# A change to a kernel

A Trainium2 kernel in raw Bass. Each change is traced through the code before it is run; then its result is given, and at the end why.

## The inputs

The reference program's inputs, by name, type and shape:

~~~text
x: float32 [12500, 128]
src: int32 [212500]
dst: int32 [212500]
edge_weight: float32 [212500]
L0_gnn_W1: float32 [128, 64]
L0_gnn_a_src1: float32 [64]
L0_gnn_a_dst1: float32 [64]
L0_gnn_b1: float32 [64]
L0_gnn_W2: float32 [64, 128]
L0_gnn_a_src2: float32 [128]
L0_gnn_a_dst2: float32 [128]
L0_gnn_b2: float32 [128]
L1_gnn_Wq: float32 [128, 128]
L1_gnn_bq: float32 [128]
L1_gnn_Wk: float32 [128, 128]
L1_gnn_bk: float32 [128]
L1_gnn_Wv: float32 [128, 128]
L1_gnn_bv: float32 [128]
L1_gnn_Wskip: float32 [128, 128]
L1_gnn_bskip: float32 [128]
L1_gnn_Wo: float32 [128, 128]
L1_gnn_bo: float32 [128]
L1_gnn_g1: float32 [128]
L1_gnn_b1: float32 [128]
L1_gnn_Wf1: float32 [128, 512]
L1_gnn_bf1: float32 [512]
L1_gnn_Wf2: float32 [512, 128]
L1_gnn_bf2: float32 [128]
L1_gnn_g2: float32 [128]
L1_gnn_b2: float32 [128]
L2_gnn_Wm: float32 [257, 128]
L2_gnn_bm: float32 [128]
L2_gnn_W1: float32 [256, 128]
L2_gnn_b1: float32 [128]
L2_gnn_W2: float32 [128, 128]
L2_gnn_b2: float32 [128]
~~~

## The kernel

This version passes the check below. Parts that the changes do not touch are left out, as marked.

~~~python
import concourse.bass as bass
from concourse import mybir
from contextlib import ExitStack
P = 128
G = 16
GE = G * P
SLOTS = 3
QUAD = 4
QUADS = G // QUAD
NT = 125
BANK = 512
BIG = 1e30
C_IN = 128
HID = 64
ROW1 = HID + 2
# ... lines 16 to 19 left out
EPS_SM = 1e-16
# ... lines 21 to 27 left out
    parts = [
        ("ident", np.eye(P)),
        ("iota", np.broadcast_to(p, (P, P))),
        ("ones", np.ones((P, P))),
        ("head_of_row", p[:, None] % HEADS == np.arange(HEADS)[None, :]),
        ("chunk_of_row", p[:, None] // HEADS == np.arange(G)[None, :]),
# ... lines 34 to 42 left out
def build(nc, t, out):
    fp32, i32 = mybir.dt.float32, mybir.dt.int32
    ALU, ACT, AX = mybir.AluOpType, mybir.ActivationFunctionType, mybir.AxisListType
    DVE_ONLY, SP_ONLY = (mybir.EngineType.DVE,), (mybir.EngineType.SP,)
    ds = bass.ds
    N = t["x"].shape[0]
# ... lines 49 to 51 left out
    NW = N + P
    assert NG >= 2 * SLOTS
    _, CONST = constants()
# ... lines 55 to 71 left out
    def dram(name, shape, dt=fp32):
        return nc.dram_tensor(name, shape, dt, kind="Internal").ap()
    def sbuf(ctx, name, shape, dt=fp32):
        return ctx.enter_context(nc.sbuf_tensor(f"{name}_{ctx.number}", list(shape), dt))
    def psum(ctx, name, shape):
        return ctx.enter_context(nc.psum_tensor(f"{name}_{ctx.number}", list(shape), fp32))
    def sem(ctx, name):
        ctx.semaphores.append(nc.alloc_semaphore(f"{name}_{ctx.number}"))
        return ctx.semaphores[-1]
    def wait(eng, semaphore, value):
        if not isinstance(value, int) or value > 0:
            eng.wait_ge(semaphore, value)
    def wait_apart(eng, semaphore, value, past):
        if not isinstance(value, int):
            value = eng.to_reg(value)
        eng.wait_ge(*past)
        wait(eng, semaphore, value)
    def spread(ap, *dims):
        return bass.AP(ap.tensor, ap.offset, [list(ap.ap[0]), *[list(d) for d in dims]])
    def over_partitions(ap, n):
        return bass.AP(ap.tensor, ap.offset, [[0, n], *[list(d) for d in ap.ap]])
# ... lines 93 to 101 left out
    def turns_loop(eng, turns, body):
        body(0)
        if turns > 2:
            with eng.Fori(1, turns - 1) as i:
                body(i)
        if turns > 1:
            body(turns - 1)
    class Chain:
        def __init__(self, eng, semaphore, past=None):
            self.eng, self.semaphore, self.per_turn, self.past = eng, semaphore, 0, past
        def turn(self, i):
            self.i, self.at = i, 0
        def note(self, instruction):
            self.at += 1
            if isinstance(self.i, int) and self.i == 0:
                self.per_turn = self.at
            instruction.then_inc(self.semaphore, 1)
        def settle(self, apart=False):
            if apart:
                wait_apart(self.eng, self.semaphore, self.i * self.per_turn + self.at, self.past)
            else:
                self.eng.wait_ge(self.semaphore, self.i * self.per_turn + self.at)
        def link(self, instruction, apart=False):
            self.note(instruction)
            self.settle(apart)
# ... lines 127 to 136 left out
    table1 = dram("table1", (N, ROW1))
    x1 = dram("x1", (N, C_IN))
    x2 = dram("x2", (N, C_IN))
    x3 = dram("x3", (N, C_IN))
# ... lines 141 to 151 left out
    acc = sbuf(whole, "acc", [P, 2, NW])
    def const(name, rows=P, cols=None):
        at, n = CONST[name]
        return consts[0:rows, at:at + (cols or n)]
    ident, iota, ones = const("ident"), const("iota"), const("ones")
    def turns_of(S):
        assert N % (NT * S) == 0
        return N // (NT * S)
    def halves_of(S):
        return range(0, (S + 1) // 2), range((S + 1) // 2, S)
    def parts_loop(eng, turns, part):
        def turn(i):
            part((i, 0), None if isinstance(i, int) and i == 0 else (i - 1, 1))
            part((i, 1), (i, 0))
        turn(0)
        turn(1)
        with eng.Fori(2, turns - 1) as i:
            turn(i)
        turn(turns - 1)
        part(None, (turns - 1, 1))
    def parts_ahead_loop(eng, turns, part):
        def turn(i):
            last = isinstance(i, int) and i == turns - 1
            part((i, 1), (i, 0), None if isinstance(i, int) and i == 0 else (i - 1, 1))
            part(None if last else (i + 1, 0), (i, 1), (i, 0))
# ... lines 177 to 183 left out
    def node_rows(table, b):
        return table[ds(b * NT, NT), :]
# ... lines 186 to 199 left out
    def gat_weights(ctx, w, a_src, a_dst, k_in, k_out):
        return dict(
            w=sbuf(ctx, "w", [k_in, k_out]), w_T=sbuf(ctx, "w_T", [k_out, k_in]),
            a=sbuf(ctx, "a", [k_out, 2]), w_T_ps=psum(ctx, "w_T_ps", [k_out, k_in]),
            wa_ps=psum(ctx, "wa_ps", [k_in, 2]), to_dst=sbuf(ctx, "to_dst", [k_in, P]),
            to_src=sbuf(ctx, "to_src", [k_in, k_out + 1]), loads=((w, a_src, a_dst)))
    WIDE = 4
    TURN = WIDE * NT
    assert N % TURN == 0
    def turn_rows(table, i):
        return table[i * TURN:(i + 1) * TURN, :].rearrange("(p s) c -> p s c", s=WIDE)
    def of_tile(columns, s):
        return columns[:, s:TURN:WIDE]
    def prepare_and_first():
        TURNS = N // TURN
        TILES = NCH // P
        GROUPS = [range(a, min(a + WIDE, TILES)) for a in range(0, TILES, WIDE)]
        UNITS = [(group, part) for group in range(len(GROUPS)) for part in range(3)]
# ... lines 218 to 220 left out
        with Phase() as ctx:
            W = dict(w=sbuf(ctx, "w", [C_IN, HID]), w_T=sbuf(ctx, "w_T", [HID, C_IN]), a=sbuf(ctx, "a", [HID, 2]),
                     to_dst=sbuf(ctx, "to_dst", [C_IN, P]), to_src=sbuf(ctx, "to_src", [C_IN, HID + 1]))
# ... lines 224 to 230 left out
            h_T = [sbuf(ctx, f"h_T{n}", [C_IN, TURN]) for n in range(2)]
# ... lines 232 to 242 left out
            turned = [psum(ctx, f"turned{n}", [P, BANK]) for n in range(2)]
            rows_ps = [psum(ctx, f"rows_ps{n}", [P, BANK]) for n in range(2)]
            dst_ps = [psum(ctx, f"dst_ps{n}", [P, BANK]) for n in range(2)]
            unit_ps = [psum(ctx, f"unit_ps{n}", [P, BANK]) for n in range(2)]
            products_of = lambda n: rows_ps[n][0:NT, 0:WIDE * (HID + 1)].rearrange("p (s c) -> p s c", s=WIDE)
            w_T_ps, wa_ps = dst_ps[0][0:HID, 0:C_IN], dst_ps[1][:, 0:2]
            consts_in, weights_in, pads_set = (sem(ctx, n) for n in ("consts_in", "weights_in", "pads_set"))
            w_turned, w_T_copied, wa_ready, weights_ready = (
                sem(ctx, n) for n in ("w_turned", "w_T_copied", "wa_ready", "weights_ready"))
            x_in = [sem(ctx, f"x_in{n}") for n in range(3)]
            rows_stored = [sem(ctx, f"rows_stored{n}") for n in range(2)]
            stats_ready, var_ready, std_ready, rstd_ready, y_ready, h_T_turned, h_T_ready, products, rows_ready = (
# ... lines 255 to 257 left out
            steps, group_ready, unit_turned, unit_ready, edges_stored, rest_stored = (
                sem(ctx, n) for n in ("steps", "group_ready", "unit_turned", "unit_ready", "edges_stored", "rest_stored"))
# ... lines 260 to 264 left out
            with nc.Block() as block:
                @block.sync
                def _(sp):
# ... lines 268 to 271 left out
                    def load_x(i):
                        sp.dma_start(x[i % 3][:], turn_rows(t["x"], i)).then_inc(x_in[i % 3], 16)
# ... lines 274 to 320 left out
                def _(dve):
# ... lines 322 to 347 left out
                    def link(instruction):
                        done[0] += 1
                        instruction.then_inc(steps, 1)
                        dve.wait_ge(steps, done[0])
                    def structure(n):
# ... lines 353 to 356 left out
                        first = spread(dst[:, a:a + 1, 1:2], [P + 2, b - a], [0, P])
# ... lines 358 to 366 left out
                        nc.vector.tensor_reduce(whole_c[:, a:b], start[:, a:b, :], axis=AX.X, op=ALU.min).then_inc(group_ready, 1)
                    def unit_out(u):
                        n, part = UNITS[u]
# ... lines 370 to 373 left out
                    for i in range(TURNS + 1):
                        if i < TURNS:
                            statistics(i)
                        if i == 0:
                            dve.wait_ge(w_turned, 1)
                            nc.vector.tensor_copy(W["w_T"][:], w_T_ps).then_inc(w_T_copied, 1)
                        if i in group_of_turn:
                            structure(group_of_turn[i])
                        if i == 0:
                            dve.wait_ge(wa_ready, 1)
                            nc.vector.tensor_copy(W["to_src"][:, 0:HID], W["w"][:])
                            nc.vector.tensor_copy(W["to_src"][:, HID:HID + 1], wa_ps[:, 0:1])
                            nc.vector.tensor_copy(W["to_dst"][:], spread(wa_ps[:, 1:2], [0, P])).then_inc(weights_ready, 1)
# ... lines 387 to 391 left out
                def _(act):
                    def root(i):
                        act.wait_ge(var_ready, i + 1)
                        nc.scalar.activation(std[i % 2][:], mean_var[i % 2][:, :, 1], ACT.Sqrt, bias=eps[:]).then_inc(std_ready, 1)
                    def relu(i):
                        act.wait_ge(h_T_turned, i + 1)
                        wait(act, products, i - 1)
                        nc.scalar.activation(h_T[i % 2][:], turned[i % 2][:, 0:TURN], ACT.Relu).then_inc(h_T_ready, 1)
                    def copy_products(i):
                        act.wait_ge(products, i + 1)
                        wait(act, rows_stored[i % 2], 16 * (i // 2))
                        nc.scalar.activation(rows[i % 2][:, :, 0:HID + 1], products_of(i % 2), ACT.Copy)
                        nc.scalar.activation(acc[:, 1, i * TURN:(i + 1) * TURN], dst_ps[i % 2][:, 0:TURN], ACT.Copy).then_inc(rows_ready, 1)
# ... lines 405 to 412 left out
                    def store_unit(u):
                        n, part = UNITS[u]
                        cols = slice(GROUPS[n].start * P, GROUPS[n].stop * P)
                        act.wait_ge(unit_ready, u + 1)
                        nc.scalar.dma_start((src_idx, dst_local, last_local)[part][:, cols], (idx_out, *loc_out)[part][:, cols]
                                            ).then_inc(edges_stored, 16)
                    for i in range(TURNS + 2):
                        if i < TURNS:
                            root(i)
                        if 1 <= i <= TURNS:
                            relu(i - 1)
                        if i >= 2:
                            copy_products(i - 2)
# ... lines 426 to 430 left out
                def _(pe):
                    pe.wait_ge(consts_in, 16)
                    pe.wait_ge(weights_in, 48)
                    nc.tensor.transpose(w_T_ps, W["w"][:], ident).then_inc(w_turned, 1)
                    pe.wait_ge(w_T_copied, 1)
                    nc.tensor.matmul(wa_ps, W["w_T"][:], W["a"][:], start=True, stop=True).then_inc(wa_ready, 1)
                    pe.wait_ge(weights_ready, 1)
                    def turn_y(i):
                        pe.wait_ge(y_ready, i + 1)
                        wait(pe, h_T_ready, i - 1)
                        for s in range(WIDE):
                            last = nc.tensor.transpose(of_tile(turned[i % 2], s), y[i % 2][:, s, :], ident[0:NT, 0:NT])
                        last.then_inc(h_T_turned, 1)
                    def multiply(i):
                        pe.wait_ge(h_T_ready, i + 1)
                        wait(pe, rows_ready, i - 1)
                        for s in range(WIDE):
                            nc.tensor.matmul(products_of(i % 2)[:, s, :], of_tile(h_T[i % 2], s), W["to_src"][:], start=True, stop=True)
                        nc.tensor.matmul(dst_ps[i % 2][:, 0:TURN], W["to_dst"][:], h_T[i % 2][:], start=True, stop=True).then_inc(products, 1)
                    def turn_unit(u):
                        n, part = UNITS[u]
                        pe.wait_ge(group_ready, n + 1)
                        wait(pe, unit_ready, u - 1)
                        for k, c in enumerate(GROUPS[n]):
                            last = nc.tensor.transpose(unit_ps[u % 2][:, k * P:(k + 1) * P], turn_in[part][:, c, :], ident)
                        last.then_inc(unit_turned, 1)
                    for i in range(TURNS + 1):
                        if i < TURNS:
                            turn_y(i)
                        if i:
                            multiply(i - 1)
# ... lines 462 to 584 stand in the diff
        return spread(ap, [1, HD], [HD, HEADS])
    def load_by_dim(load, to, ap, n):
        for d in range(HD):
            load(to[d * HEADS:(d + 1) * HEADS, :], bass.AP(ap.tensor, ap.offset + d * n, [[HD * n, HEADS], [1, n]]))
    class Rows:
        def __init__(self, ctx, name, eps):
            buffers = lambda n, *shape: [sbuf(ctx, f"{name}_{n}{m}", list(shape)) for m in range(2)]
            self.eps = eps
            self.stats = buffers("stats", NT, WIDE, 6)
            self.mean_var = buffers("mean_var", NT, WIDE, 2)
            self.std, self.rstd, self.shift = (buffers(n, NT, WIDE) for n in ("std", "rstd", "shift"))
# ... lines 596 to 605 left out
        def root(self, act, n):
            act.wait_ge(self.var_ready, n + 1)
            nc.scalar.activation(self.std[n % 2][:], self.mean_var[n % 2][:, :, 1], ACT.Sqrt, bias=self.eps[:]).then_inc(self.std_ready, 1)
        def factors(self, dve, n, shift=True):
            dve.wait_ge(self.std_ready, n + 1)
            nc.vector.reciprocal(self.rstd[n % 2][:], self.std[n % 2][:]).then_inc(self.rstd_ready, 1)
            dve.wait_ge(self.rstd_ready, n + 1)
            if shift:
                nc.vector.scalar_tensor_tensor(self.shift[n % 2][:], self.mean_var[n % 2][:, :, 0], -1.0, self.rstd[n % 2][:],
                                               ALU.mult, ALU.mult).then_inc(self.shift_ready, 1)
        def act_scale(self, act, n, to, rows, kind=ACT.Identity):
            act.wait_ge(self.shift_ready, n + 1)
            for s in range(WIDE):
                last = nc.scalar.activation(to[:, s, :], rows[:, s, :], kind,
                                            bias=self.shift[n % 2][:, s:s + 1], scale=self.rstd[n % 2][:, s:s + 1])
            return last
    def nodes_third():
        TURNS = N // TURN
        QKV = 3 * C_IN
        with Phase() as ctx:
            w_gat = sbuf(ctx, "w_gat", [ROW1, C_IN + 1])
            bias = sbuf(ctx, "bias", [NT, C_IN])
# ... lines 628 to 632 left out
            buffers = lambda name, n, *shape: [sbuf(ctx, f"{name}{m}", list(shape)) for m in range(n)]
            rden = buffers("rden", 2, NT, WIDE)
            x, xn = (buffers(n, 3, NT, WIDE, C_IN) for n in ("x", "xn"))
            y, q = (buffers(n, 2, NT, WIDE, C_IN) for n in ("y", "q"))
            kv = buffers("kv", 2, NT, WIDE, 2 * C_IN)
            h_T = buffers("h_T", 2, C_IN, TURN)
            norm = Rows(ctx, "norm", eps)
            conv_ps = psum(ctx, "conv_ps", [P, 2, BANK])
            h_T_ps = psum(ctx, "h_T_ps", [P, BANK])
# ... lines 642 to 646 left out
            weights_in, gat_in, gat_set, gat_ready, weights_ready = (
                sem(ctx, n) for n in ("weights_in", "gat_in", "gat_set", "gat_ready", "weights_ready"))
            x_in, x_stored = ([sem(ctx, f"{n}{m}") for m in range(3)] for n in ("x_in", "x_stored"))
            h_stored, q_stored, kv_stored = ([sem(ctx, f"{n}{m}") for m in range(2)] for n in ("h_stored", "q_stored", "kv_stored"))
            (convolved, den_ready, rden_ready, x_shifted, xn_ready, y_ready, turned, h_ready, q_projected, kv_projected, q_copied, q_ready,
             kv_ready) = (sem(ctx, n) for n in ("convolved", "den_ready", "rden_ready", "x_shifted", "xn_ready", "y_ready",
                                                "turned", "h_ready", "q_projected", "kv_projected", "q_copied", "q_ready", "kv_ready"))
            LOADS = 6
            cols = lambda n: slice(n * TURN, (n + 1) * TURN)
            there = lambda n: 0 <= n < TURNS
            with nc.Block() as block:
                @block.sync
                def _(sp):
                    def load_x(n):
                        sp.dma_start(x[n % 3][:], turn_rows(t["x"], n)).then_inc(x_in[n % 3], 16)
                    sp.wait_ge(gat_set, 1)
                    sp.dma_start(w_gat[0:HID, 0:C_IN], t["L0_gnn_W2"]).then_inc(gat_in, 16)
                    sp.dma_start(bias[:], over_partitions(t["L0_gnn_b2"], NT)).then_inc(gat_in, 16)
                    load_x(0)
                    load = lambda to, ap: sp.dma_start(to, ap).then_inc(weights_in, 16)
# ... lines 667 to 674 left out
                    for k in range(-1, TURNS + 1):
                        if there(k + 1):
                            sp.wait_ge(xn_ready, k + 2)
                            sp.dma_start(turn_rows(x1, k + 1), xn[(k + 1) % 3][:]).then_inc(x_stored[(k + 1) % 3], 16)
# ... lines 679 to 751 left out
                def _(act):
# ... lines 753 to 756 left out
                    def copy_h(n):
                        act.wait_ge(turned, n + 1)
                        wait(act, q_projected, n - 1)
                        wait(act, h_stored[n % 2], 16 * (n // 2))
                        nc.scalar.activation(h_T[n % 2][:], h_T_ps[:, 0:TURN], ACT.Copy).then_inc(h_ready, 1)
# ... lines 762 to 922 left out
    def pool_gathers(pool, begun, idx_in, used, per_group, table, idx, rows, parts=1):
# ... lines 924 to 943 left out
        _, values = nc.values_load_multi_w_load_instructions(
            base[0:1, ds(c, n)], engines=engines, min_val=0, max_val=N,
            skip_runtime_bounds_check_because="a dst, or N for padding")
# ... lines 947 to 967 left out
            first, steps = sem(ctx, "first"), sem(ctx, "steps")
# ... lines 969 to 991 left out
                def _(pool):
                    pool_gathers_in_line(pool, idx_in, summed, QUADS, table1, idx, rows)
# ... lines 994 to 1139 left out
                sem(ctx, n) for n in ("steps", "distance", "hot_ready", "hot_T_turned", "hot_T_ready",
                                      "q_expanded", "multiplied"))
# ... lines 1142 to 1177 left out
                def _(pool):
                    pool_gathers(pool, begun, idx_in, summed, PAIRS, kv_rows, idx, rows, parts=QUADS)
# ... lines 1180 to 1186 left out
                    def multiply(g, slot, j):
                        k_rows = rows[slot][:, j * QUAD:(j + 1) * QUAD, 0:C_IN]
                        dve.wait_ge(q_expanded, g * QUADS + (j + 1))
                        dve.wait_ge(rows_in[slot][j], gathered(g, slot) + 16 * QUAD)
                        nc.vector.tensor_tensor(k_rows, k_rows, q_edge[:], ALU.mult).then_inc(multiplied, 1)
                    def score(g, slot, j):
                        k_rows = rows[slot][:, j * QUAD:(j + 1) * QUAD, 0:C_IN]
                        dve.wait_ge(multiplied, g * QUADS + (j + 1))
                        out_ = sm.score[:, j * QUAD * HEADS:(j + 1) * QUAD * HEADS]
                        last = nc.vector.tensor_reduce(
                            out_.rearrange("e (c h) -> e c h", h=HEADS),
                            k_rows.rearrange("e c (h d) -> e c h d", d=HD), axis=AX.X, op=ALU.add)
                        if j == QUADS - 1:
                            last.then_inc(sm.score_ready, 1)
# ... lines 1201 to 1365 left out
        TURNS = N // TURN
# ... lines 1367 to 1395 left out
            den_ready, rden_ready = sem(ctx, "den_ready"), sem(ctx, "rden_ready")
# ... lines 1397 to 1425 left out
                    def load_x(n):
                        sp.dma_start(x[n % 3][:], turn_rows(x1, n)).then_inc(x_in[n % 3], 16)
# ... lines 1428 to 1502 left out
                    def normalise(n):
                        dve.wait_ge(expanded, n + 1)
                        wait(dve, projected, n - 1)
                        nc.vector.tensor_tensor(conv[n % 2][:], acc[:, 0, cols(n)], rden_ps, ALU.mult).then_inc(conv_ready, 1)
# ... lines 1507 to 1722 left out
                def _(pool):
                    pool_gathers_in_line(pool, idx_in, messages, QUADS, zs_rows, idx, rows)
# ... lines 1725 to 1757 left out
                def _(act):
                    def step(now, one_back, two_back, three_back, four_back):
                        if two_back:
                            g, slot, j = two_back
                            act.wait_ge(turned_ready, g * QUADS + (j + 1))
                            wait(act, summed, g * QUADS + (j - 1))
                            nc.scalar.activation(max_rows[j % 2][:], turned[j % 2][:], ACT.Copy).then_inc(max_ready, 1)
                    steps(act, step)
# ... lines 1766 to 1798 left out
    def nodes_fifth():
        TURNS = N // TURN
        with Phase() as ctx:
# ... lines 1802 to 1805 left out
            buffers = lambda name, n, *shape: [sbuf(ctx, f"{name}{m}", list(shape)) for m in range(n)]
            z_T = buffers("z_T", 3, C_IN, TURN)
            x, xn = (buffers(n, 3, NT, WIDE, C_IN) for n in ("x", "xn"))
# ... lines 1809 to 1811 left out
            dst_ps, hidden_ps, node_ps = ([psum(ctx, f"{n}{m}", [P, BANK]) for m in range(2)] for n in ("dst_ps", "hidden_ps", "node_ps"))
            rows_of = lambda n: node_ps[n % 2][0:NT, :].rearrange("p (s c) -> p s c", s=WIDE)
            dst_in, weights_in, bias_in, eps_set = (sem(ctx, n) for n in ("dst_in", "weights_in", "bias_in", "eps_set"))
            z_in, x_in, x_stored = ([sem(ctx, f"{n}{m}") for m in range(3)] for n in ("z_in", "x_in", "x_stored"))
            h_stored = [sem(ctx, f"h_stored{m}") for m in range(2)]
            dst_ready, shifted, agg_ready, hidden_turned, hidden_ready, updated, x_shifted, xn_ready, h_ready = (
                sem(ctx, n) for n in ("dst_ready", "shifted", "agg_ready", "hidden_turned", "hidden_ready", "updated",
                                      "x_shifted", "xn_ready", "h_ready"))
            cols = lambda n: slice(n * TURN, (n + 1) * TURN)
            there = lambda n: 0 <= n < TURNS
            with nc.Block() as block:
                @block.sync
                def _(sp):
                    def load_z(n):
                        sp.dma_start(z_T[n % 3][:], h2_T[:, cols(n)]).then_inc(z_in[n % 3], 16)
                    def load_x(n):
                        sp.dma_start(x[n % 3][:], turn_rows(x2, n)).then_inc(x_in[n % 3], 16)
# ... lines 1829 to 1859 left out
                def _(pool):
                    pool.wait_ge(bias_in, 48)
                    for n in range(TURNS):
                        pool.wait_ge(x_in[n % 3], 16 * (n // 3 + 1))
                        nc.gpsimd.tensor_tensor(x[n % 3][:], x[n % 3][:], spread(b_2[:], [0, WIDE], [1, C_IN]), ALU.add).then_inc(x_shifted, 1)
# ... lines 1865 to 1910 left out
                def _(pe):
                    pe.wait_ge(dst_in, 16)
                    def times_w_dst(n):
                        pe.wait_ge(z_in[n % 3], 16 * (n // 3 + 1))
                        wait(pe, shifted, n - 1)
                        nc.tensor.matmul(dst_ps[n % 2][:, 0:TURN], w_dst[:], z_T[n % 3][:], start=True, stop=True).then_inc(dst_ready, 1)
                    def hidden_layer(n):
# ... lines 1918 to 1920 left out
                        nc.tensor.matmul(hidden_ps[n % 2][:, 0:TURN], w_agg[:], agg[n % 2][:], start=False, stop=True).then_inc(hidden_turned, 1)
# ... lines 1922 to 1927 left out
                    for k in range(-1, TURNS + 1):
                        if there(k + 1):
                            times_w_dst(k + 1)
                        if k == 0:
                            pe.wait_ge(weights_in, 48)
# ... lines 1933 to 1936 left out
    def edges_mean():
        with Phase() as ctx:
# ... lines 1939 to 1950 left out
            with nc.Block() as block:
                @block.sync
                def _(sp):
                    sp.dma_start(idx[:], src_idx).then_inc(idx_in, 16)
                    sp.dma_start(base[:], win_base.rearrange("(a c) -> a c", a=1)).then_inc(fixed_in, 16)
                    groups_loop(sp, lambda g, slot: load_edges(sp, g, slot, local, dst_local, local_in, hot_ready))
                @block.gpsimd
                def _(pool):
                    pool_gathers_in_line(pool, idx_in, summed, QUADS, h3_rows, idx, rows)
                @block.vector
                def _(dve):
                    nc.vector.memset(acc[:, 0, :], 0.0).then_inc(begun, 1)
                    nc.vector.memset(acc[0:1, 1, :], 0.0).then_inc(begun, 1)
# ... lines 1964 to 1970 left out
                    def adds(g, slot, j):
                        at = load_bases(base, g * G + j * QUAD, QUAD, DVE_ONLY)
                        dve.wait_ge(summed, g * QUADS + (j + 1))
                        for n in range(QUAD):
                            k = j * QUAD + n
                            win = acc[:, 0, ds(at[n], P)]
                            wait(dve, added, 2 * (g * G + k) - 1)
                            nc.vector.tensor_tensor(win, win, window[:, j, n, :], ALU.add).then_inc(added, 1)
                            win = acc[0:1, 1, ds(at[n], P)]
# ... lines 1980 to 1983 left out
                    there = lambda g: not isinstance(g, int) or 0 <= g < NG
# ... lines 1985 to 1994 left out
                    adds(NG - 1, (NG - 1) % SLOTS, QUADS - 1)
                @block.tensor
                def _(pe):
                    pe.wait_ge(begun, 1)
                    def body(g, slot):
                        for j in range(QUADS):
                            pe.wait_ge(rows_in[slot][j], gathered(g, slot) + 16 * QUAD)
                            pe.wait_ge(hot_ready, g * QUADS + (j + 1))
                            wait(pe, added, 2 * ((g - 1) * G + (j + 1) * QUAD))
                            for n in range(QUAD):
                                nc.tensor.matmul(window[:, j, n, :], rows[slot][:, j * QUAD + n, :], hot[j][:, n, :], start=True, stop=True)
# ... lines 2006 to 2086 stand in the diff
    whole.close()
_INS = ["x", "src", "dst", "edge_weight",
        "L0_gnn_W1", "L0_gnn_a_src1", "L0_gnn_a_dst1", "L0_gnn_b1",
        "L0_gnn_W2", "L0_gnn_a_src2", "L0_gnn_a_dst2", "L0_gnn_b2",
        "L1_gnn_Wq", "L1_gnn_bq", "L1_gnn_Wk", "L1_gnn_bk", "L1_gnn_Wv", "L1_gnn_bv",
        "L1_gnn_Wskip", "L1_gnn_bskip", "L1_gnn_Wo", "L1_gnn_bo", "L1_gnn_g1", "L1_gnn_b1",
        "L1_gnn_Wf1", "L1_gnn_bf1", "L1_gnn_Wf2", "L1_gnn_bf2", "L1_gnn_g2", "L1_gnn_b2",
        "L2_gnn_Wm", "L2_gnn_bm", "L2_gnn_W1", "L2_gnn_b1", "L2_gnn_W2", "L2_gnn_b2"]
def kernel(**inputs):
    import numpy as _np
    import concourse.bacc as _bacc
    from concourse import mybir as _mybir
# ... lines 2099 to 2102 left out
    for name, a in named:
        arrays[f"in_{name}"] = a
        t[name] = nc.dram_tensor(f"in_{name}", a.shape, _mybir.dt.from_np(a.dtype), kind="ExternalInput").ap()
    out = nc.dram_tensor("out", inputs["x"].shape, _mybir.dt.float32, kind="ExternalOutput").ap()
# ... lines 2107 to 2109 left out
~~~

## The check

Each version is built for the chip and then run in the instruction-level simulator with its race detector on. The run must end, and the outputs must be finite and agree with the reference within bounds. A version can fail by a data race, a semaphore race, a deadlock, NaN or inf, wrong values, a read of memory that it has not written, or a refusal by the build. The simulator fills memory that was never written with NaN and refuses most reads of bytes that still belong to an earlier tile.

## Change 1, to the kernel above

~~~diff
--- before.py
+++ after.py
@@ -462,123 +462,126 @@
                         if i in unit_of_turn:
                             turn_unit(unit_of_turn[i])
     def nodes_second():
-        S = 5
-        TURNS = turns_of(S)
-        HALVES = halves_of(S)
+        TURNS = N // TURN
         with Phase() as ctx:
-            W = gat_weights(ctx, t["L0_gnn_W2"], t["L0_gnn_a_src2"], t["L0_gnn_a_dst2"], HID, C_IN)
+            w = sbuf(ctx, "w", [HID, C_IN])
+            w_T = sbuf(ctx, "w_T", [C_IN, HID])
+            a = sbuf(ctx, "a", [C_IN, 2])
+            to_scores = sbuf(ctx, "to_scores", [NT, 2, HID])
             bias = sbuf(ctx, "bias", [NT, HID])
-            sums = [sbuf(ctx, f"sums{s}", [ROW1, NT]) for s in range(S)]
-            rden = [sbuf(ctx, f"rden{s}", [NT, 1]) for s in range(S)]
-            rows = [sbuf(ctx, f"rows{s}", [NT, ROW1]) for s in range(S)]
-            h_T = [sbuf(ctx, f"h_T{s}", [HID, NT]) for s in range(S)]
-            bank = [psum(ctx, f"bank{s}", [P, BANK]) for s in range(S)]
-            node_ps = [bank[s][0:NT, 0:ROW1] for s in range(S)]
-            h_T_ps = [bank[s][0:HID, ROW1:ROW1 + NT] for s in range(S)]
-            dst_ps = [bank[s][:, ROW1 + NT:ROW1 + 2 * NT] for s in range(S)]
-            src_ps = [bank[s][0:NT, ROW1 + 2 * NT:ROW1 + 2 * NT + 1] for s in range(S)]
-            weights_in, w_turned, w_T_copied = (sem(ctx, n) for n in ("weights_in", "w_turned", "w_T_copied"))
-            wa_ready, weights_ready = (sem(ctx, n) for n in ("wa_ready", "weights_ready"))
-            steps = [[sem(ctx, f"steps{n}_{half}") for half in range(2)] for n in range(2)]
-            stored = [sem(ctx, f"stored{s}") for s in range(S)]
-            sums_ready, node_ready, h_ready, h_T_turned, h_T_ready, products, rows_ready = (
-                sem(ctx, n) for n in ("sums_ready", "node_ready", "h_ready", "h_T_turned", "h_T_ready",
-                                      "products", "rows_ready"))
+            buffers = lambda name, n, *shape: [sbuf(ctx, f"{name}{m}", list(shape)) for m in range(n)]
+            rden = buffers("rden", 2, NT, WIDE)
+            rows = buffers("rows", 3, NT, WIDE, ROW1)
+            parts = buffers("parts", 2, NT, WIDE, 2, HID)
+            scores = buffers("scores", 2, NT, WIDE, 2)
+            w_T_ps = psum(ctx, "w_T_ps", [C_IN, HID])
+            to_scores_ps = psum(ctx, "to_scores_ps", [NT, 2, HID])
+            sums_ps, dst_ps = ([psum(ctx, f"{n}{m}", [P, BANK]) for m in range(2)] for n in ("sums_ps", "dst_ps"))
+            sums_of = lambda n: sums_ps[n % 2][0:NT, 0:WIDE * ROW1].rearrange("p (s c) -> p s c", s=WIDE)
+            weights_in, bias_in, w_turned, w_T_copied, to_scores_made, weights_ready, ones_set = (
+                sem(ctx, n) for n in ("weights_in", "bias_in", "w_turned", "w_T_copied", "to_scores_made", "weights_ready", "ones_set"))
+            stored = [sem(ctx, f"stored{m}") for m in range(3)]
+            turned, den_ready, rden_ready, divided, h_ready, parts_ready, scores_ready, src_ready, dst_turned, dst_copied = (
+                sem(ctx, n) for n in ("turned", "den_ready", "rden_ready", "divided", "h_ready", "parts_ready", "scores_ready",
+                                      "src_ready", "dst_turned", "dst_copied"))
+            cols = lambda n: slice(n * TURN, (n + 1) * TURN)
+            there = lambda n: 0 <= n < TURNS
             with nc.Block() as block:
                 @block.sync
                 def _(sp):
-                    sp.dma_start(W["w"][:], t["L0_gnn_W2"]).then_inc(weights_in, 16)
-                    sp.dma_start(W["a"][:, 0:1], t["L0_gnn_a_src2"].rearrange("(k a) -> k a", a=1)).then_inc(weights_in, 16)
-                    sp.dma_start(W["a"][:, 1:2], t["L0_gnn_a_dst2"].rearrange("(k a) -> k a", a=1)).then_inc(weights_in, 16)
-                    sp.dma_start(bias[:], over_partitions(t["L0_gnn_b1"], NT)).then_inc(weights_in, 16)
-                    def turn(i):
-                        for s in range(S):
-                            sp.wait_ge(rows_ready, i * S + s + 1)
-                            sp.wait_ge(weights_in, 64)
-                            sp.dma_start(node_rows(table1, i * S + s), rows[s][:]).then_inc(stored[s], 16)
-                    turns_loop(sp, TURNS, turn)
-                    for s in range(S):
-                        sp.wait_ge(stored[s], 16 * TURNS)
+                    sp.dma_start(w[:], t["L0_gnn_W2"]).then_inc(weights_in, 16)
+                    sp.dma_start(a[:, 0:1], t["L0_gnn_a_src2"].rearrange("(k a) -> k a", a=1)).then_inc(weights_in, 16)
+                    sp.dma_start(a[:, 1:2], t["L0_gnn_a_dst2"].rearrange("(k a) -> k a", a=1)).then_inc(weights_in, 16)
+                    sp.dma_start(bias[:], over_partitions(t["L0_gnn_b1"], NT)).then_inc(bias_in, 16)
+                    sp.wait_ge(ones_set, 1)
+                    for n in range(TURNS):
+                        sp.wait_ge(src_ready, n + 1)
+                        sp.dma_start(turn_rows(table1, n), rows[n % 3][:]).then_inc(stored[n % 3], 16)
+                    for m in range(3):
+                        sp.wait_ge(stored[m], 16 * len(range(m, TURNS, 3)))
                 @block.vector
                 def _(dve):
-                    for s in range(S):
-                        nc.vector.memset(rows[s][:, HID + 1:ROW1], 1.0)
+                    for m in range(3):
+                        last = nc.vector.memset(rows[m][:, :, HID + 1:ROW1], 1.0)
+                    last.then_inc(ones_set, 1)
                     dve.wait_ge(w_turned, 1)
-                    nc.vector.tensor_copy(W["w_T"][:], W["w_T_ps"][:]).then_inc(w_T_copied, 1)
-                    dve.wait_ge(wa_ready, 1)
-                    nc.vector.tensor_copy(W["to_src"][:, 0:1], W["wa_ps"][:, 0:1])
-                    nc.vector.tensor_copy(W["to_dst"][:], spread(W["wa_ps"][:, 1:2], [0, P])).then_inc(weights_ready, 1)
-                    def normalise(i, half, chain):
-                        for s in HALVES[half]:
-                            dve.wait_ge(node_ready, i * S + s + 1)
-                            wait(dve, stored[s], i * 16)
-                            h = rows[s][:, 0:HID]
-                            chain.link(nc.vector.tensor_scalar(rden[s][:], node_ps[s][:, HID + 1:ROW1], EPS_SM, None, ALU.add))
-                            chain.link(nc.vector.reciprocal(rden[s][:], rden[s][:]))
-                            chain.link(nc.vector.scalar_tensor_tensor(
-                                rows[s][:, 0:HID], node_ps[s][:, 0:HID], rden[s][:], bias[:],
-                                ALU.mult, ALU.add))
-                            nc.vector.tensor_scalar(h, h, 0.0, None, ALU.max).then_inc(h_ready, 1)
-                    chains = [[Chain(dve, steps[n][half]) for half in range(2)] for n in range(2)]
-                    def part(first, second):
-                        if first:
-                            one = chains[0][first[1]]
-                            one.turn(first[0])
-                            normalise(*first, one)
-                    parts_loop(dve, TURNS, part)
+                    nc.vector.tensor_copy(w_T[:], w_T_ps[:]).then_inc(w_T_copied, 1)
+                    dve.wait_ge(to_scores_made, 1)
+                    nc.vector.tensor_copy(to_scores[:], to_scores_ps[:]).then_inc(weights_ready, 1)
+                    dve.wait_ge(bias_in, 16)
+                    def divide(n):
+                        dve.wait_ge(turned, n + 1)
+                        nc.vector.tensor_scalar(rden[n % 2][:], sums_of(n)[:, :, HID + 1], EPS_SM, None, ALU.add).then_inc(den_ready, 1)
+                        dve.wait_ge(den_ready, n + 1)
+                        nc.vector.reciprocal(rden[n % 2][:], rden[n % 2][:]).then_inc(rden_ready, 1)
+                        dve.wait_ge(rden_ready, n + 1)
+                        wait(dve, stored[n % 3], 16 * (n // 3))
+                        for s in range(WIDE):
+                            last = nc.vector.scalar_tensor_tensor(rows[n % 3][:, s, 0:HID], sums_of(n)[:, s, 0:HID], rden[n % 2][:, s:s + 1], bias[:],
+                                                                  ALU.mult, ALU.add)
+                        last.then_inc(divided, 1)
+                    def times(n):
+                        dve.wait_ge(h_ready, n + 1)
+                        h = rows[n % 3][:, :, 0:HID]
+                        nc.vector.tensor_tensor(parts[n % 2][:], spread(h, [ROW1, WIDE], [0, 2], [1, HID]),
+                                                spread(to_scores[:], [0, WIDE], [HID, 2], [1, HID]), ALU.mult).then_inc(parts_ready, 1)
+                    def score(n):
+                        wait(dve, src_ready, n - 1)
+                        wait(dve, dst_turned, n - 1)
+                        dve.wait_ge(parts_ready, n + 1)
+                        nc.vector.tensor_reduce(scores[n % 2][:], parts[n % 2][:], axis=AX.X, op=ALU.add).then_inc(scores_ready, 1)
+                    dve.wait_ge(weights_ready, 1)
+                    for k in range(TURNS + 1):
+                        if there(k):
+                            divide(k)
+                        if there(k - 1):
+                            times(k - 1)
+                            score(k - 1)
                 @block.scalar
                 def _(act):
-                    act.wait_ge(weights_ready, 1)
-                    def copy_sums(i, half):
-                        for s in HALVES[half]:
-                            wait(act, node_ready, i * S - S + s + 1)
-                            nc.scalar.activation(sums[s][:], acc[0:ROW1, 0, ds((i * S + s) * NT, NT)], ACT.Copy).then_inc(sums_ready, 1)
-                    def copy_h(i, half):
-                        for s in HALVES[half]:
-                            act.wait_ge(h_T_turned, i * S + s + 1)
-                            nc.scalar.activation(h_T[s][:], h_T_ps[s], ACT.Copy).then_inc(h_T_ready, 1)
-                    def copy_products(i, half):
-                        for s in HALVES[half]:
-                            act.wait_ge(products, i * S + s + 1)
-                            nc.scalar.activation(acc[:, 1, ds((i * S + s) * NT, NT)], dst_ps[s], ACT.Copy)
-                            nc.scalar.activation(rows[s][:, HID:HID + 1], src_ps[s], ACT.Copy).then_inc(rows_ready, 1)
-                    def part(first, second):
-                        if first:
-                            copy_sums(*first)
-                        if second:
-                            copy_h(*second)
-                            copy_products(*second)
-                    parts_loop(act, TURNS, part)
+                    def relu(n):
+                        act.wait_ge(divided, n + 1)
+                        h = rows[n % 3][:, :, 0:HID]
+                        nc.scalar.activation(h, h, ACT.Relu).then_inc(h_ready, 1)
+                    def put_src(n):
+                        act.wait_ge(scores_ready, n + 1)
+                        nc.scalar.activation(rows[n % 3][:, :, HID], scores[n % 2][:, :, 0], ACT.Copy).then_inc(src_ready, 1)
+                    def put_dst(n):
+                        act.wait_ge(dst_turned, n + 1)
+                        nc.scalar.activation(acc[:, 1, cols(n)], dst_ps[n % 2][:, 0:TURN], ACT.Copy).then_inc(dst_copied, 1)
+                    for k in range(TURNS + 2):
+                        if there(k):
+                            relu(k)
+                        if there(k - 1):
+                            put_src(k - 1)
+                        if there(k - 2):
+                            put_dst(k - 2)
                 @block.tensor
                 def _(pe):
-                    pe.wait_ge(weights_in, 64)
-                    nc.tensor.transpose(W["w_T_ps"][:], W["w"][:], ident[0:HID, 0:HID]).then_inc(w_turned, 1)
+                    pe.wait_ge(weights_in, 48)
+                    nc.tensor.transpose(w_T_ps[:], w[:], ident[0:HID, 0:HID]).then_inc(w_turned, 1)
+                    def turn_sums(n):
+                        wait(pe, divided, n - 1)
+                        for s in range(WIDE):
+                            last = nc.tensor.transpose(sums_of(n)[:, s, :], of_tile(acc[0:ROW1, 0, cols(n)], s), ident[0:ROW1, 0:ROW1])
+                        last.then_inc(turned, 1)
+                    def turn_dst(n):
+                        pe.wait_ge(scores_ready, n + 1)
+                        wait(pe, dst_copied, n - 1)
+                        for s in range(WIDE):
+                            last = nc.tensor.matmul(of_tile(dst_ps[n % 2], s), spread(scores[n % 2][:, s:s + 1, 1], [0, P]), ident[0:NT, 0:NT],
+                                                    start=True, stop=True)
+                        last.then_inc(dst_turned, 1)
+                    turn_sums(0)
                     pe.wait_ge(w_T_copied, 1)
-                    nc.tensor.matmul(W["wa_ps"][:], W["w_T"][:], W["a"][:], start=True, stop=True).then_inc(wa_ready, 1)
-                    pe.wait_ge(weights_ready, 1)
-                    def turn_sums(i, half):
-                        for s in HALVES[half]:
-                            pe.wait_ge(sums_ready, i * S + s + 1)
-                            wait(pe, rows_ready, i * S - S + s + 1)
-                            nc.tensor.transpose(node_ps[s], sums[s][:], ident[0:ROW1, 0:ROW1]).then_inc(node_ready, 1)
-                    def turn_h(i, half):
-                        for s in HALVES[half]:
-                            wait_apart(pe, h_ready, i * S + s + 1, (weights_ready, 1))
-                            nc.tensor.transpose(h_T_ps[s], rows[s][:, 0:HID], ident[0:NT, 0:NT]).then_inc(h_T_turned, 1)
-                    def multiply(i, half):
-                        for s in HALVES[half]:
-                            pe.wait_ge(h_T_ready, i * S + s + 1)
-                            nc.tensor.matmul(src_ps[s], h_T[s][:], W["to_src"][:, 0:1],
-                                             start=True, stop=True)
-                            nc.tensor.matmul(dst_ps[s], W["to_dst"][:], h_T[s][:], start=True, stop=True).then_inc(products, 1)
-                    def part(first, second):
-                        if second:
-                            turn_h(*second)
-                        if first:
-                            turn_sums(*first)
-                        if second:
-                            multiply(*second)
-                    parts_loop(pe, TURNS, part)
+                    for m in range(2):
+                        last = nc.tensor.matmul(to_scores_ps[:, m, :], spread(a[:, m:m + 1], [0, NT]), w_T[:], start=True, stop=True)
+                    last.then_inc(to_scores_made, 1)
+                    for k in range(TURNS + 1):
+                        if there(k + 1):
+                            turn_sums(k + 1)
+                        if there(k - 1):
+                            turn_dst(k - 1)
     def by_feature(ap):
         return ap.rearrange("(f a) -> f a", a=1)
     def head_major_to_dim_major(ap):
@@ -2006,81 +2009,60 @@
                             nc.tensor.matmul(count[:, j, :, :], ones[:, 0:1], hot[j][:], start=True, stop=True).then_inc(summed, 1)
                     groups_loop(pe, body)
     def nodes_last():
-        S = 5
-        TURNS = turns_of(S)
-        HALVES = halves_of(S)
+        TURNS = N // TURN
         with Phase() as ctx:
-            x = [sbuf(ctx, f"x{s}", [NT, C_IN]) for s in range(S)]
-            sums = [sbuf(ctx, f"sums{s}", [C_IN, NT]) for s in range(S)]
-            counts = [sbuf(ctx, f"counts{s}", [1, NT]) for s in range(S)]
-            rcount = [sbuf(ctx, f"rcount{s}", [NT, 1]) for s in range(S)]
-            xn = [sbuf(ctx, f"xn{s}", [NT, C_IN]) for s in range(S)]
-            sums_ps = [psum(ctx, f"sums_ps{s}", [NT, C_IN + 1]) for s in range(S)]
-            steps = [sem(ctx, f"steps{half}") for half in range(2)]
-            x_in, stored = ([sem(ctx, f"{n}{s}") for s in range(S)] for n in ("x_in", "stored"))
-            sums_ready, turned, out_ready = (sem(ctx, n) for n in ("sums_ready", "turned", "out_ready"))
+            buffers = lambda name, n, *shape: [sbuf(ctx, f"{name}{m}", list(shape)) for m in range(n)]
+            x, xn = (buffers(n, 4, NT, WIDE, C_IN) for n in ("x", "xn"))
+            rcount = buffers("rcount", 3, NT, WIDE)
+            sums_ps = [psum(ctx, f"sums_ps{m}", [P, WIDE, C_IN]) for m in range(3)]
+            count_ps = [psum(ctx, f"count_ps{m}", [P, WIDE]) for m in range(3)]
+            x_in, stored = ([sem(ctx, f"{n}{m}") for m in range(4)] for n in ("x_in", "stored"))
+            turned, count_ready, rcount_ready, out_ready = (sem(ctx, n) for n in ("turned", "count_ready", "rcount_ready", "out_ready"))
+            cols = lambda n: slice(n * TURN, (n + 1) * TURN)
             with nc.Block() as block:
                 @block.sync
                 def _(sp):
-                    def load_x(b, s):
-                        sp.dma_start(x[s][:], node_rows(x3, b)).then_inc(x_in[s], 16)
-                    for s in range(S):
-                        load_x(s, s)
-                    def turn(i):
-                        for s in range(S):
-                            sp.wait_ge(out_ready, i * S + s + 1)
-                            sp.wait_ge(x_in[s], 16)
-                            sp.dma_start(node_rows(out, i * S + s), xn[s][:]).then_inc(stored[s], 16)
-                            if not (isinstance(i, int) and i == TURNS - 1):
-                                load_x(i * S + s + S, s)
-                    turns_loop(sp, TURNS, turn)
-                    for s in range(S):
-                        sp.wait_ge(stored[s], 16 * TURNS)
+                    def load_x(n):
+                        sp.dma_start(x[n % 4][:], turn_rows(x3, n)).then_inc(x_in[n % 4], 16)
+                    for n in range(4):
+                        load_x(n)
+                    for n in range(TURNS):
+                        sp.wait_ge(out_ready, n + 1)
+                        sp.dma_start(turn_rows(out, n), xn[n % 4][:]).then_inc(stored[n % 4], 16)
+                        if n + 4 < TURNS:
+                            load_x(n + 4)
+                    for m in range(4):
+                        sp.wait_ge(stored[m], 16 * len(range(m, TURNS, 4)))
                 @block.vector
                 def _(dve):
-                    chains = [Chain(dve, steps[half]) for half in range(2)]
-                    def result(i, half):
-                        chain = chains[half]
-                        chain.turn(i)
-                        for s in HALVES[half]:
-                            dve.wait_ge(turned, i * S + s + 1)
-                            chain.note(nc.vector.tensor_scalar(rcount[s][:], sums_ps[s][:, C_IN:C_IN + 1], 1.0, None, ALU.max))
-                        chain.settle()
-                        for s in HALVES[half]:
-                            chain.note(nc.vector.reciprocal(rcount[s][:], rcount[s][:]))
-                        chain.settle()
-                        for s in HALVES[half]:
-                            dve.wait_ge(x_in[s], i * 16 + 16)
-                            wait(dve, stored[s], i * 16)
-                            nc.vector.scalar_tensor_tensor(xn[s][:], sums_ps[s][:, 0:C_IN], rcount[s][:], x[s][:], ALU.mult, ALU.add).then_inc(out_ready, 1)
-                    def part(first, second):
-                        if second:
-                            result(*second)
-                    parts_loop(dve, TURNS, part)
-                @block.scalar
-                def _(act):
-                    def copy_sums(i, half):
-                        for s in HALVES[half]:
-                            cols = ds((i * S + s) * NT, NT)
-                            wait(act, turned, i * S - S + s + 1)
-                            nc.scalar.activation(counts[s][:], acc[0:1, 1, cols], ACT.Copy)
-                            nc.scalar.activation(sums[s][:], acc[:, 0, cols], ACT.Copy).then_inc(sums_ready, 1)
-                    def part(first, second):
-                        if first:
-                            copy_sums(*first)
-                    parts_loop(act, TURNS, part)
+                    def reciprocals(n):
+                        wait(dve, out_ready, n - 2)
+                        dve.wait_ge(turned, n + 1)
+                        nc.vector.tensor_scalar(rcount[n % 3][:], count_ps[n % 3][0:NT, :], 1.0, None, ALU.max).then_inc(count_ready, 1)
+                        dve.wait_ge(count_ready, n + 1)
+                        nc.vector.reciprocal(rcount[n % 3][:], rcount[n % 3][:]).then_inc(rcount_ready, 1)
+                    def result(n):
+                        dve.wait_ge(rcount_ready, n + 1)
+                        dve.wait_ge(x_in[n % 4], 16 * (n // 4 + 1))
+                        wait(dve, stored[n % 4], 16 * (n // 4))
+                        for s in range(WIDE):
+                            last = nc.vector.scalar_tensor_tensor(xn[n % 4][:, s, :], sums_ps[n % 3][0:NT, s, :], rcount[n % 3][:, s:s + 1],
+                                                                  x[n % 4][:, s, :], ALU.mult, ALU.add)
+                        last.then_inc(out_ready, 1)
+                    reciprocals(0)
+                    for n in range(TURNS):
+                        if n + 1 < TURNS:
+                            reciprocals(n + 1)
+                        result(n)
                 @block.tensor
                 def _(pe):
-                    def turn_sums(i, half):
-                        for s in HALVES[half]:
-                            wait(pe, out_ready, i * S - S + s + 1)
-                            pe.wait_ge(sums_ready, i * S + s + 1)
-                            nc.tensor.transpose(sums_ps[s][:, 0:C_IN], sums[s][:], ident)
-                            nc.tensor.matmul(sums_ps[s][:, C_IN:C_IN + 1], counts[s][:], ones[0:1, 0:1], start=True, stop=True).then_inc(turned, 1)
-                    def part(first, second):
-                        if first:
-                            turn_sums(*first)
-                    parts_loop(pe, TURNS, part)
+                    for n in range(TURNS):
+                        wait(pe, out_ready, n - 2)
+                        for s in range(WIDE):
+                            nc.tensor.transpose(sums_ps[n % 3][0:NT, s, :], of_tile(acc[:, 0, cols(n)], s), ident)
+                        for s in range(WIDE):
+                            last = nc.tensor.matmul(count_ps[n % 3][0:NT, s:s + 1], of_tile(acc[0:1, 1, cols(n)], s), ones[0:1, 0:1], start=True, stop=True)
+                        last.then_inc(turned, 1)
     for phase in (prepare_and_first, lambda: edges_gat(True), nodes_second, lambda: edges_gat(False), nodes_third, edges_transformer,
                   nodes_fourth, edges_max, nodes_fifth, edges_mean, nodes_last):
         phase()
~~~

### Trace

1. The hunks, in order.
 - `nodes_second` set-up: `TURNS = N // TURN` (TURN = 500). New SBUF: w, w_T, a, to_scores, rden x2, rows x3, parts x2, scores x2. New PSUM: w_T_ps, to_scores_ps, sums_ps x2, dst_ps x2. Semaphores are renamed.
 - SP: three loads on weights_in, one on bias_in, then stores of table1 from rows[n % 3].
 - DVE: memsets, copies, divide / times / score.
 - ACT: relu / put_src / put_dst. The copy of acc into sums is gone.
 - PE: turn_sums reads acc directly, and turn_dst multiplies by ident.
 - `nodes_last`: x, xn x4, rcount x3, sums_ps x3, count_ps x3. The ACT block is removed, and PE reads acc directly.

2. Algebra of the weights. `nc.tensor.matmul(to_scores_ps[:, m, :], spread(a[:, m:m + 1], [0, NT]), w_T[:]...)` has K = 128 and a stationary operand of [128,125] with step 0. Its output is [125,64], with every row equal to W·a_m. m = 0 is src and m = 1 is dst. Then `parts` = h times that row, and the reduce over X gives [125,4,2]. put_src writes column 0 of scores into row column HID, and the ones sit at HID+1. The old table used the same columns. Operand partition counts: transpose of w is [64,128] to [128,64] with ident 64x64.

3. Node order. `of_tile(acc[0:ROW1, 0, cols(n)], s)` takes columns s, s+4, …, which is 125 of them. Partition p of tile s is node 500n + 4p + s. `turn_rows` is "(p s) c -> p s c", the same node. For dst, `of_tile(dst_ps[n % 2], s)` puts partition p's score at column 4p + s, and `acc[:, 1, cols(n)]` receives 500 columns in order. The output of each dst matmul is out[q, j] = Σk score[k]·ident[k, j] = score[j], shape [128,125]. Correct.

4. Do several start=True matmuls in one bank destroy each other? dst_ps takes four, with interleaved columns. The Trainium skill's PSUM page says first_mm clears bits over the bank but not data, and nothing accumulates afterwards. The data stays.

5. sums_ps: 4·66 = 264 floats, inside 512. PE: turn_sums(0) and turn_sums(1) have no wait. turn_sums(2) waits divided ≥ 1, so divide(0), the last reader of sums_ps0, is over. A middle trip, turn_sums(7), waits divided ≥ 6, which is divide(5) in the same bank. DVE reads only after turned ≥ n+1. The den_ready increment precedes the divided one on DVE, so both kinds of read are covered.

6. rden[n % 2]: the tensor_scalar of n = 2 overwrites what the four products of n = 0 read. It waits turned ≥ 3, and PE gave that after divided ≥ 1. The in-place reciprocal waits den_ready n+1, and the products wait rden_ready n+1. Each read-after-write on DVE has its semaphore.

7. rows[n % 3]: divide(3) waits stored[0] ≥ 16, so store 0 has landed. relu waits divided, times waits h_ready, and the store waits src_ready n+1. Is column HID safe against store n-3? put_src(n) waits scores_ready, which follows divided, which follows the stored wait. Column HID+1 is written only by the memsets, and SP waits ones_set. That increment hangs on the third memset only, but the VectorE queue is strict FIFO. times(n) reads columns 0:64, while put_src writes 64, so no overlap.

8. parts[n % 2]: times(2) overwrites what the reduce of n = 0 read. times(2) waits h_ready ≥ 3. ACT's relu(2) at k = 2 follows put_src(0) at k = 1, which waited scores_ready ≥ 1. The reduce waits parts_ready. scores[n % 2]: score(2) waits src_ready ≥ 1 and dst_turned ≥ 1, so both readers of scores0 have ended. The PE read of scores is behind scores_ready n+1.

9. dst_ps: turn_dst(2) waits dst_copied ≥ 1. put_dst waits dst_turned n+1. ACT and PE therefore never meet in one of these banks.

10. Deadlock? PE k = 0 gives turned 2. DVE divide(0), divide(1), then times(0) needs relu(0), which needs only divided 1. score(0) runs, then PE k = 1: turn_sums(2) after divided 1, then turn_dst(0). ACT k = 1: relu(1), put_src(0). In a middle turn, turn_dst(n) on PE k = n+1 needs put_dst(n-2) on ACT k = n, behind put_src(n-1) and relu(n). These need score(n-1) and divide(n), and divide(n) needs turn_sums(n), issued on PE k = n-1. divide(n) needs store n-3, hence put_src(n-3), which is earlier. Last trip: PE k = TURNS does turn_dst(TURNS-1), and ACT k = TURNS+1 does put_dst(TURNS-1). No cycle.

11. Set-up order: PE waits weights_in 48, all three loads, and w_T_copied before to_scores_ps. DVE waits to_scores_made, bias_in 16, and its own weights_ready. Do stores finish? SP waits stored[m] for len(range(m, TURNS, 3)) stores each. Complete.

12. Operand shapes: `spread(h, [ROW1, WIDE], [0, 2], [1, HID])` and its partner have three free dims, as has the output [4,2,64]. This fits the 3-D patterns of tensor_tensor. Every VectorE instruction takes at most one PSUM tensor: the products read sums_ps, and bias and rden are in SBUF. Start partitions are all 0.

13. `nodes_last`, PSUM. sums_ps is 4·128·4 = 2048 B, one bank each; count_ps is 16 B each. Could the small count_ps tensors share one bank, with DVE reading count n while PE writes count n+1? The previous form had five sums_ps of 516 B with just that overlap on different s, so packing would have collided there too in code that passes. With a bank apiece there are 6 of 8. The allocator's lines are not printed; this leaves some doubt.

14. Trips of `nodes_last`. PE n = 3 waits out_ready ≥ 1, so result(0) has left sums_ps0, and count_ps0 was read before that. DVE order: reciprocals 0, 1, result 0, reciprocals 2, result 1, reciprocals 3 (waits out_ready ≥ 1, turned ≥ 4). rcount[0] is free then. result(n) may find rcount_ready at n+2, but both increments come in order from one FIFO engine, so n+1 still means trip n. No cycle: PE 3 needs only result(0).

15. x and xn, four deep. load_x(4) follows out_ready ≥ 1, so x[0] has been read and load 0 has landed (DVE waited x_in[0] ≥ 16). result(4) waits x_in[0] ≥ 32 and stored[0] ≥ 16. The initial four loads need TURNS ≥ 4; N divides by both 625 and 500, so it is at least 2500, giving 5. The increments of each slot do not overlap. SP's final waits count every store.

16. Counts: lhsT [1,125] of acc row 0 plane 1, rhs ones[0:1,0:1], out [125,1] in column s. Partition p matches node 4p+s. The sums transpose is [128,125] to [125,128]. Good.

17. Removed waits: ACT once carried the first acc read. PE now reads acc at the start of `nodes_last`, so the phase boundary must order DVE's adds before it. The end of Block/Phase is not printed. The removed ACT read was equally the block's first act with no wait, so the boundary carries DVE to another engine.

18. Weighing. The riskiest new access is the direct PE read of acc across the phase boundary, closed by the block boundary. Next is the reuse of scores by three engines, closed by `wait(dve, dst_turned, n - 1)` and `wait(dve, src_ready, n - 1)`. No printed line leads to a failure, so the forecast is that the version passes. Residual doubt lies in the unseen allocator and in step-0 stationary operands.

Verdict before the run: it passes the check (chance of passing: 86 in 100).

### Result

The version passed the check.

## Why change 1 passed

A near version failed with a data race:

~~~text
RaceCondition: Single-core race (core 0)
WRITE(rcount0_12) without proper synchronization with prior op READ(rcount0_12) which is DVE instruction #22566, but this WRITE is only synchronized with DVE instructions through #22564.
Prior Instruction I-51575 : DVE TensorScalarPtr wait:S[x_in0_12]>=16 out=[dt.float32@xn0_12_set:[[512, 125], [1, 128]]] in=[dt.float32@sums_ps0_12_set:[[512, 125], [1, 128]], dt.float32@rcount0_12_set:[[4, 125], [1, 1]], dt.float32@x0_12_set:[[512, 125], [1, 128]]] op0=AluOpType.mult reverse0=False op1=AluOpType.add reverse1=False apply_transpose=False is_tensor_scalar_addr=False is_scalar_tensor_tensor=True is_tensor_tensor_scan=False negate_second_output=False 
[cut]
~~~

From that version to this one:

~~~diff
--- before.py
+++ after.py
@@ -2014,5 +2014,5 @@
             buffers = lambda name, n, *shape: [sbuf(ctx, f"{name}{m}", list(shape)) for m in range(n)]
             x, xn = (buffers(n, 4, NT, WIDE, C_IN) for n in ("x", "xn"))
-            rcount = buffers("rcount", 2, NT, WIDE)
+            rcount = buffers("rcount", 3, NT, WIDE)
             sums_ps = [psum(ctx, f"sums_ps{m}", [P, WIDE, C_IN]) for m in range(3)]
             count_ps = [psum(ctx, f"count_ps{m}", [P, WIDE]) for m in range(3)]
@@ -2037,8 +2037,9 @@
                 def _(dve):
                     def reciprocals(n):
+                        wait(dve, out_ready, n - 2)
                         dve.wait_ge(turned, n + 1)
-                        nc.vector.tensor_scalar(rcount[n % 2][:], count_ps[n % 3][0:NT, :], 1.0, None, ALU.max).then_inc(count_ready, 1)
+                        nc.vector.tensor_scalar(rcount[n % 3][:], count_ps[n % 3][0:NT, :], 1.0, None, ALU.max).then_inc(count_ready, 1)
                         dve.wait_ge(count_ready, n + 1)
-                        nc.vector.reciprocal(rcount[n % 2][:], rcount[n % 2][:]).then_inc(rcount_ready, 1)
+                        nc.vector.reciprocal(rcount[n % 3][:], rcount[n % 3][:]).then_inc(rcount_ready, 1)
                     def result(n):
                         dve.wait_ge(rcount_ready, n + 1)
@@ -2046,5 +2047,5 @@
                         wait(dve, stored[n % 4], 16 * (n // 4))
                         for s in range(WIDE):
-                            last = nc.vector.scalar_tensor_tensor(xn[n % 4][:, s, :], sums_ps[n % 3][0:NT, s, :], rcount[n % 2][:, s:s + 1],
+                            last = nc.vector.scalar_tensor_tensor(xn[n % 4][:, s, :], sums_ps[n % 3][0:NT, s, :], rcount[n % 3][:, s:s + 1],
                                                                   x[n % 4][:, s, :], ALU.mult, ALU.add)
                         last.then_inc(out_ready, 1)
~~~

The easiest place to break is `rcount` in `nodes_last`. VectorE calls `reciprocals(n + 1)` before `result(n)`, so a slot is rewritten soon after its last readers. With three slots, `reciprocals(3)` is the first reuse of slot 0. It begins with `wait(dve, out_ready, n - 2)`, that is `out_ready` ≥ 1, the increment on the last product of `result(0)`. The tensor engine gives `turned` = 4 only after its own `out_ready` ≥ 1, so `dve.wait_ge(turned, n + 1)` orders the same pair a second time.

The near version had two slots and no `out_ready` wait there. `reciprocals(2)` rewrote `rcount0` right after `result(0)`. Its `turned` ≥ 3 proves nothing about `result(0)`, because the tensor engine's trip 2 has an `out_ready` value of 0 and skips the wait. The message names a WRITE of `rcount0_12` against a READ by DVE instruction #22566, ordered only through #22564. The reader waits `x_in0_12` ≥ 16 and writes `xn0_12`: a product of trip 0. The writer is cut off; likely it is the `tensor_scalar` of trip 2.

The deciding rule comes from the message: being on one DVE queue does not order the read before the write. What the race would do on a chip is not run.

The trace in hindsight. The forecast was right. Step 14 decided it: `reciprocals(3)` "waits out_ready ≥ 1, turned ≥ 4", so slot 0 is free. Step 18 ranked the `acc` read and the reuse of `scores` as riskiest and did not name `rcount`, where the near version failed. Step 13 rested on the unseen allocator and step 17 on the unseen phase boundary. The pass settles for the simulator the bank placement, the `acc` read by the tensor engine and the step-0 stationary operands; for the chip these stay not run.

To carry over. When a loop is reordered so that a producer on one VectorE queue runs a trip ahead of its consumer, count the slots and find a semaphore wait that proves the old slot's last reader finished; queue order did not count here.
